# A change to a kernel

A Trainium2 kernel in raw Bass. Each change is traced through the code before it is run; then its result is given, and at the end why.

## The inputs

From the reference program:

~~~python
kernel_name = 'mk_gnn_ffn_d2_gnn_r32_44c3b0'
~~~

The reference program's inputs, by name, type and shape:

~~~text
x: float32 [3125, 256]
src: int32 [53125]
dst: int32 [53125]
edge_attr_64: float32 [53125, 64]
L0_gnn_Wq: float32 [256, 256]
L0_gnn_Wk: float32 [256, 256]
L0_gnn_Wv: float32 [256, 256]
L0_gnn_We: float32 [64, 8]
L0_gnn_Wo: float32 [256, 256]
L0_gnn_bo: float32 [256]
L0_ffn_W1: float32 [256, 1024]
L0_ffn_b1: float32 [1024]
L0_ffn_Wg: float32 [1024, 8]
L0_ffn_bg: float32 [8]
L0_ffn_Wd: float32 [8, 1024, 256]
L0_ffn_bd: float32 [8, 256]
L1_gnn_W1: float32 [256, 256]
L1_gnn_W2: float32 [256, 256]
L1_gnn_b: float32 [256]
L1_ffn_Wr: float32 [256, 8]
L1_ffn_br: float32 [8]
L1_ffn_ln_g: float32 [8, 256]
L1_ffn_ln_b: float32 [8, 256]
L1_ffn_W1: float32 [8, 256, 1024]
L1_ffn_b1: float32 [8, 1024]
L1_ffn_W2: float32 [8, 1024, 256]
L1_ffn_b2: float32 [8, 256]
~~~

## The kernel

This version passes the check below. Parts that the changes do not touch are left out, as marked.

~~~python
from contextlib import ExitStack
import concourse.bass as bass
from concourse import mybir
F32 = mybir.dt.float32
BF16 = mybir.dt.bfloat16
I32 = mybir.dt.int32
ALU = mybir.AluOpType
ACT = mybir.ActivationFunctionType
AX = mybir.AxisListType
N_NODES, D = 3125, 256
N_EDGES, ED = 53125, 64
H, DH = 8, 32
X, C = 8, 1024
P = 125
T = N_NODES // P
G = 5
NG = T // G
E = 128
# ... lines 19 to 23 left out
GI = 4
GQ = 8
NK = J // G
# ... lines 27 to 33 left out
KD, KC = D // 128, C // 128
S = 128
# ... lines 36 to 40 left out
HALVES = ((0, 112), (112, P))
# ... lines 42 to 45 left out
        self.sem, self.n, self.base = sem, 0, 0
    def link(self, eng, ins):
        ins.then_inc(self.sem, 1)
        self.n += 1
        eng.wait_ge(self.sem, self.base + self.n)
# ... lines 51 to 55 left out
def build(nc, x, src, dst, edge_attr_64, L0_gnn_Wq, L0_gnn_Wk, L0_gnn_Wv, L0_gnn_We, L0_gnn_Wo, L0_gnn_bo,
          L0_ffn_W1, L0_ffn_b1, L0_ffn_Wg, L0_ffn_bg, L0_ffn_Wd, L0_ffn_bd, L1_gnn_W1, L1_gnn_W2, L1_gnn_b,
          L1_ffn_Wr, L1_ffn_br, L1_ffn_ln_g, L1_ffn_ln_b, L1_ffn_W1, L1_ffn_b1, L1_ffn_W2, L1_ffn_b2, out):
    top = ExitStack()
    def sb(ctx, name, shape, dt=F32):
        return ctx.enter_context(nc.sbuf_tensor(name, shape, dt))
# ... lines 62 to 65 left out
    def sem(name):
        return top.enter_context(nc.semaphore(name))
    def dram(name, shape, dt=F32):
        return nc.dram_tensor(name, shape, dt, kind="Internal").ap()
    def rows_of_tiles(a):
        return a.rearrange("(t p) d -> p t d", p=P)
    with top:
# ... lines 73 to 82 left out
        tok1 = dram("tok1", [N_NODES, D])
# ... lines 84 to 87 left out
        n_sb = n_rows[0:P]
# ... lines 89 to 91 left out
        before = sb(top, "before", [E, E])
        ones = sb(top, "ones", [128, 128])
        rank8 = sb(top, "rank8", [P, T, X])
# ... lines 95 to 106 left out
        logits = sb(top, "logits", [P, T, X])
        gate_b = sb(top, "gate_b", [P, X])
        gate = sb(top, "gate", [P, 2, T])
# ... lines 110 to 164 left out
        def sem0(name):
            sems0.append(nc.alloc_semaphore(name=name))
# ... lines 167 to 183 left out
        def sem1(name):
            sems1.append(nc.alloc_semaphore(name=name))
# ... lines 186 to 189 left out
        with ExitStack() as st:
# ... lines 191 to 336 left out
            def _(act):
# ... lines 338 to 354 left out
                def apply_norm(i):
                    act.wait_ge(s_rstd, i + 1)
                    for t in range(i * G, (i + 1) * G):
                        last = nc.scalar.activation(x0[:, t, :], x0[:, t, :], ACT.Identity, bias=shift0[:, t:t + 1],
                                                    scale=rstd0[:, t:t + 1])
                    last.then_inc(s_n0, 1)
                def fetch_normed(i):
                    act.wait_ge(s_tr0, i + 1)
                    for b in range(3):
                        n = min(4, G * KD - 4 * b)
                        at = i * G * KD + 4 * b
# ... lines 366 to 409 left out
            def _(pe):
# ... lines 411 to 427 left out
                def dst_row(t):
                    pe.wait_ge(s_rowe, t + 1)
                    at = sel[:, t * P:(t + 1) * P]
# ... lines 431 to 598 left out
        with ExitStack() as st:
# ... lines 600 to 639 left out
            def _(sp):
                def load_ea(i, g, tail):
                    at = bass.ds((i * GI * G + g * G) * ED, G * ED)
# ... lines 643 to 836 left out
            def _(v):
# ... lines 838 to 857 left out
                v.sem_inc(s_kt, GI)
                v.sem_inc(s_kfree, 3)
                k_onehots(0, K_SLOT[0], 0)
                for n in range(NK):
                    g, row, at = n % GI, qr[:, n % GQ], slice(n * G, (n + 1) * G)
# ... lines 863 to 866 left out
                    nc.vector.tensor_tensor(oh_hi[:, g], iota_row[:, 0:T].unsqueeze(1).to_broadcast([E, G, T]),
                                            hi[:, at].unsqueeze(2).to_broadcast([E, G, T]), ALU.is_equal).then_inc(s_oh, 1)
# ... lines 869 to 874 left out
                    nc.vector.tensor_reduce(dots[:, :, at].rearrange("p h u -> p u h"),
                                            row.rearrange("p u (h d) -> p u h d", h=H), AX.X, ALU.add).then_inc(s_free, 1)
# ... lines 877 to 879 left out
        qr_ctx.close()
        for s in sems0:
            nc.release_semaphore(s)
        x_sb = sb(top, "x_sb", [P, T, D])
# ... lines 884 to 891 stand in the diff
        w1 = sb(v_ctx, "w1_3", [128, KD, C])
# ... lines 893 to 899 stand in the diff
        with ExitStack() as st:
            fmax = sb(st, "fmax", [E, H, J])
            rmax = sb(st, "rmax", [E, H, J])
            sums = sb(st, "sums", [E, J, H])
# ... lines 904 to 923 left out
            def _(sp):
                for n in range(4):
                    sp.dma_start(dot[:, 2 * n:2 * n + 2, :], dot_rows[2 * n:2 * n + 2].rearrange("h (p j) -> p h j", p=E)).then_inc(s_dot[n], 16)
                sp.wait_ge(s_next, 1)
                sp.dma_start(next_i[0:FULL - 1, :], dst[0:FULL * J].rearrange("(p j) -> p j", p=FULL)[1:FULL, 0:1],
                             allow_slow_non_contiguous=True).then_inc(s_next, 16)
                sp.dma_start(next_i[FULL - 1:FULL, :], dst[FULL * J:FULL * J + 1].rearrange("(p j) -> p j", p=1),
                             allow_slow_non_contiguous=True).then_inc(s_next, 16)
# ... lines 932 to 988 left out
            def _(v):
# ... lines 990 to 1019 left out
                nc.vector.tensor_scalar(carry_on[:], carry_on[:], key[:, 1:2], None, ALU.is_equal).then_inc(s_cont, 1)
                v.wait_ge(s_rowsT, 1)
# ... lines 1022 to 1031 left out
                nc.vector.tensor_tensor(ext[:, 3, 0:E - 1], ext[:, 1, 1:E], gap[:, 2, 1:E], ALU.add).then_inc(s_lr, 1)
                v.wait_ge(s_lrT, 1)
# ... lines 1034 to 1039 left out
                for h in range(H):
                    nc.vector.tensor_tensor(rmax[:, h, :], score[:, h, :], rmax[:, h, :], ALU.subtract).then_inc(s_m, 1)
                for h in range(H):
                    v.wait_ge(s_ex, h + 1)
                    last = nc.vector.tensor_tensor_scan(sums[:, :, h], same[:], fmax[:, h, :], 0.0, ALU.mult, ALU.add)
                last.then_inc(s_sums, 1)
                v.wait_ge(s_xback, 48)
                link(nc.vector.tensor_tensor(x_sb[:], x_sb[:], bo[:].unsqueeze(1).to_broadcast([P, T, D]), ALU.add))
                v.wait_ge(s_over, 1)
# ... lines 1049 to 1058 stand in the diff
        s_lgT, s_res, s_fold = sem2("logits_turned"), sem2("residual_ready"), sem2("fold_made")
        s_tok = [sem(f"tokens{n}_stored") for n in range(2)]
        s_base = [sem(f"residual{n}_stored") for n in range(2)]
        HALF = (313, 312)
        with ExitStack() as st:
# ... lines 1064 to 1076 left out
            def _(sp):
                for n, rows in enumerate((sum0, sum1)):
                    sp.dma_start(rows[N_NODES:N_NODES + 2 * S], x[0:2 * S]).then_inc(s_base[n], 16)
                with sp.Fori(0, NG) as i:
# ... lines 1081 to 1084 left out
                    for a, b in HALVES:
                        sp.dma_start(rows_of_tiles(tok0)[a:b, bass.ds(i * G, G), :], n_sb[a:b, bass.ds(i * G, G), :])\
                          .then_inc(s_tok[0], 16)
# ... lines 1088 to 1142 left out
            def _(act):
# ... lines 1144 to 1146 left out
                def gelus(i):
# ... lines 1148 to 1153 left out
                    for n in range(2 * KC):
                        m, f = n // 2, n % 2
                        act.wait_ge(s_h3, i * 2 * KC + n + 1)
                        nc.scalar.activation(hT[:, m, f * HALF[0]:f * HALF[0] + HALF[f]], psH[:, n % 2, 0:HALF[f]], ACT.Gelu,
                                             bias=b1_0[:, m:m + 1]).then_inc(s_ge3, 1)
                def keep_logits(i):
                    for f in range(2):
                        act.wait_ge(s_lg3, i * 2 + f + 1)
                        at = i * G * P + f * HALF[0]
                        nc.scalar.activation(logitsT[:, at:at + HALF[f]], psH[:, f, 0:HALF[f]], ACT.Copy).then_inc(s_lg3e, 1)
# ... lines 1164 to 1173 left out
            def _(pe):
# ... lines 1175 to 1207 left out
                def gate_logits(i):
                    pe.wait_ge(s_ge3, (i + 1) * 2 * KC)
                    for f in range(2):
                        for m in range(KC):
                            at = 32 * (m % 4)
# ... lines 1213 to 1238 left out
        v_ctx.close()
        def route(name, picks, n_blocks, done, ahead):
            s_pick, s_cum, s_onehot, s_map, s_iota, s_places, s_inblk, s_apart, s_onehot_act = (sem(name + n) for n in (
                "_picked", "_counted", "_one_hots", "_mapped", "_iota", "_places", "_in_blocks", "_slots_apart", "_one_hots_by_act"))
            s_gates, s_gturn, s_gkept, s_gst = (sem(name + n) for n in (
                "_gates_ready", "_gates_turned", "_gates_kept", "_gates_stored"))
# ... lines 1245 to 1256 stand in the diff
                step = sb(st, name + "step", [P, X, T])
                full = sb(st, name + "full", [P, X, T])
                nblk = sb(st, name + "nblk", [P, 3, X])
                slot_f = sb(st, name + "slot_f", [P, picks, T])
                slot_i = sb(st, name + "slot_i", [P, picks, T], I32)
                blk_i = sb(st, name + "blk_i", [P, picks, T], I32)
                blk_f = sb(st, name + "blk_f", [P, picks, T])
                at_f = sb(st, name + "at_f", [P, picks, T])
# ... lines 1265 to 1286 left out
                gate_t = sb(st, name + "gate_t", [picks * T, P])
                block = st.enter_context(nc.Block(no_gpsimd_drain=True))
# ... lines 1289 to 1295 stand in the diff
                    sp.dma_start(gate_rows[0:picks * N_NODES].rearrange("(n p) a -> n (p a)", p=P), gate_t[:]).then_inc(s_gst, 16)
                    sp.wait_ge(s_gst, 16)
                @block.gpsimd
                def _(pool):
# ... lines 1300 to 1306 left out
                    nc.gpsimd.iota(t_num[:], pattern=[[T, picks], [1, T]], base=0, channel_multiplier=0,
# ... lines 1308 to 1310 left out
                    for s in done:
# ... lines 1312 to 1319 stand in the diff
                        act.wait_ge(s_inblk, k + 1)
                        nc.scalar.activation(named[:, k, :, 0, :], in_block[:, k], ACT.Copy, scale=p_num[:, 0:1]).then_inc(s_onehot_act, 1)
                    if picks == 1:
                        name_rows(0)
                    k = picks - 1
# ... lines 1325 to 1330 left out
                    nc.scalar.activation(in_slot[:, k, by_act.start:T, :], far[:, by_act.start:T, :], ACT.Relu, bias=ones[0:P, 0:1],
                                         scale=-1.0).then_inc(s_onehot_act, 1)
# ... lines 1333 to 1335 left out
                def _(pe):
                    pe.wait_ge(s_pick, 3)
# ... lines 1338 to 1343 left out
                    for k in range(picks):
# ... lines 1345 to 1347 left out
                        for t in range(T):
                            last = nc.tensor.matmul(psM[0:S, 0:2 * n_blocks], in_slot[:, k, t, :],
                                                    named[:, k, t].rearrange("p a b -> p (a b)"),
                                                    start=(k == 0 and t == 0), stop=(k == picks - 1 and t == T - 1))
                    last.then_inc(s_map, 1)
                @block.vector
                def _(v):
                    link = lambda ins: dve_order.link(v, ins)
# ... lines 1356 to 1384 stand in the diff
                    link(nc.vector.tensor_copy(tot[:].rearrange("p t e -> p (t e)"), psN[0:P, T * X:2 * T * X]))
# ... lines 1386 to 1388 left out
                    link(nc.vector.tensor_tensor(full[:], run[:, T - 1, :].unsqueeze(2).to_broadcast([P, X, T]), step[:], ALU.is_gt))
                    link(nc.vector.tensor_reduce(nblk[:, 0, :], full[:], AX.X, ALU.add))
                    link(nc.vector.tensor_tensor_scan(nblk[:, 1, :], one_row[:, 0:X], nblk[:, 0, :], 0.0, ALU.mult, ALU.add))
                    link(nc.vector.tensor_tensor(nblk[:, 2, :], nblk[:, 1, :], nblk[:, 0, :], ALU.subtract))
# ... lines 1393 to 1406 left out
                    for k in range(picks):
                        link(nc.vector.tensor_tensor(in_block[:, k], over_n(blk_f, k, n_blocks), over_t(row_b, n_blocks), ALU.is_equal))
                        v.sem_inc(s_inblk, 1)
# ... lines 1410 to 1436 left out
        def experts(name, n_blocks, tok, s_tok, total, s_base, W1, W2, b2, own_w1):
# ... lines 1438 to 1445 left out
            with ExitStack() as st:
# ... lines 1447 to 1521 left out
                def _(act):
                    act.sem_inc(s_ge, 2)
                    with act.Fori(0, turns) as t:
                        for s in range(2):
                            for m in range(KC):
                                if m % (KC // 2) == 0:
                                    act.wait_ge(s_h, (t * 2 + s) * 2 + 5 + m // (KC // 2))
                                last = nc.scalar.activation(hT[s][:, m, :], psH[s][:, m * 128:(m + 1) * 128], ACT.Gelu,
                                                            bias=par[s][:, m:m + 1] if own_w1 else b1_0[:, m:m + 1])
# ... lines 1531 to 1590 left out
                def _(v):
                    def fetch_rows(t, s, order):
                        b = t * 2 + s
                        if own_w1:
                            e = v.value_load(block_e[0:1, order], min_val=0, max_val=X - 1)
                            v.wait_ge(s_ge, b + 1)
                            v.sem_inc(carrier, 1)
                            dve_order.link(v, nc.vector.tensor_copy(par[s][:], exp_flat[:, bass.ds(e * npar, npar)]))
                        v.wait_ge(s_tr, b + 3)
                        if own_w1:
                            for k in range(KD):
                                last = nc.vector.tensor_scalar(xT[s][:, k, :], psT[:, s, k * 128:(k + 1) * 128],
                                                               par[s][:, KC + k:KC + k + 1],
                                                               par[s][:, KC + KD + k:KC + KD + k + 1], ALU.mult, ALU.add)
                        else:
                            last = nc.vector.tensor_copy(xT[s][:].rearrange("p k c -> p (k c)"), psT[:, s, 0:KD * 128])
                        last.then_inc(s_xT, 1)
                    def fetch_output(t, s, slot_used=True):
                        b = t * 2 + s
                        if slot_used:
                            v.wait_ge(s_yst[s], t * 16)
                            v.sem_inc(carrier, 1)
                        if own_w1:
                            v.wait_ge(s_w2[s], (t + 1) * 16)
                            v.sem_inc(carrier, 1)
                        v.wait_ge(s_y, b + 1)
                        v.sem_inc(carrier, 1)
                        dve_order.link(v, nc.vector.tensor_tensor(yr[s][:], psY[:, s, 0:D], b2r[s][:], ALU.add))
                        v.sem_inc(s_ye, 1)
                        v.wait_ge(s_gate[s], (t + 1) * 16)
                        v.sem_inc(carrier, 1)
                        nc.vector.tensor_scalar(yr[s][:], yr[s][:], gate_s[s][:, 0:1], None, ALU.mult).then_inc(s_yg, 1)
                    v.sem_inc(s_ye, 2)
# ... lines 1624 to 1628 left out
                    with v.Fori(1, turns - 1) as t:
                        dve_order.turn(t - 1, 4 if own_w1 else 2)
                        for s in range(2):
                            fetch_rows(t + 1, s, bass.ds(t * 2 + s + 2, 1))
# ... lines 1633 to 1636 left out
        route("r0", 1, NB0, sems2, False)
        for s in sems2:
            nc.release_semaphore(s)
# ... lines 1640 to 1648 stand in the diff
            sq6 = sb(st, "sq6", [P, T])
            scale6 = sb(st, "scale6", [P, T])
            shift6 = sb(st, "shift6", [P, T])
            block = st.enter_context(nc.Block(no_gpsimd_drain=True))
            PARTS6 = (slice(0, 3), slice(3, NG))
# ... lines 1654 to 1678 left out
            def _(act):
                for i in range(NG - 1):
                    act.wait_ge(s_mv6, 1 if i < PARTS6[0].stop else 2)
                    for t in range(i * G, (i + 1) * G):
                        last = nc.scalar.activation(yt[:, t, :], x_sb[:, t, :], ACT.Identity, bias=shift6[:, t:t + 1],
                                                    scale=scale6[:, t:t + 1])
                    last.then_inc(s_f6, 1)
            @block.sync
            def _(sp):
                for i in range(NG):
                    tiles = slice(i * G, (i + 1) * G)
                    for a, b in HALVES:
                        sp.dma_start(x_sb[a:b, tiles, :], rows_of_tiles(sum0[0:N_NODES])[a:b, tiles, :]).then_inc(s_sum[i], 16)
# ... lines 1692 to 1705 left out
        PG = tuple(range(7, NK, 2))
# ... lines 1707 to 1710 left out
        s_chunk = [sem(f"f_chunk{n}_loaded") for n in range(AT)]
# ... lines 1712 to 1720 stand in the diff
            cols7 = sb(st, "cols7", [E, NP])
# ... lines 1722 to 1726 left out
            def sums(n, u):
                return psA[:, n % 2, u * D:(u + 1) * D]
# ... lines 1729 to 1765 left out
            def _(v):
                link = lambda ins: dve_order.link(v, ins)
                def rest(m):
                    _, whole, part = piece(m)
# ... lines 1770 to 1772 left out
                def low_part(m):
                    _, whole, part = piece(m)
# ... lines 1775 to 1816 left out
            def _(act):
                def high_part(m):
                    rows, whole, part = piece(m)
# ... lines 1820 to 1824 left out
                    nc.scalar.activation(whole, rows, ACT.Copy).then_inc(s_hi7, 1)
                def middle_part(m):
                    _, whole, part = piece(m)
                    act.wait_ge(s_rest7, m + 1)
                    nc.scalar.activation(part[1], whole, ACT.Copy).then_inc(s_mid7, 1)
                def widen(k):
                    if k >= CR:
                        act.wait_ge(s_named7, k - CR + 1)
                    nc.scalar.activation(col_wide[:, k % CR, :], cols7[:, k:k + 1].to_broadcast([E, P]), ACT.Copy).then_inc(s_colb, 1)
# ... lines 1834 to 1841 left out
                for n in range(NK):
                    if n in PG:
# ... lines 1844 to 1848 left out
                        nc.scalar.activation(fr[:, n % GI, G - 1, :], psP[:, k % 2, 0:D], ACT.Copy).then_inc(s_pek7, 1)
                    if n >= GI:
                        act.wait_ge(s_accst, 16 * (n - GI + 1))
# ... lines 1852 to 1857 stand in the diff
                per = len(PIECES) // NG
                for i in range(NG):
                    if i >= AT:
                        sp.wait_ge(s_hi7, (i - AT + 1) * per)
                    for a, b in HALVES:
                        sp.dma_start(chunk[a:b, i % AT], rows_of_tiles(f_rows)[a:b, i * G:(i + 1) * G, :]).then_inc(s_chunk[i % AT], 16)
                for n in range(NK):
# ... lines 1865 to 1867 left out
                    sp.dma_start(to[:, n * G:(n + 1) * G, :], acc[:, n % GI]).then_inc(s_accst, 16)
                sp.wait_ge(s_accst, 16 * NK)
        s_w8, s_b8, s_carried, s_joined, s_scaled, s_g8, s_tr8, s_t8, s_e8, s_ef, s_sq8, s_n8, s_tr8n, s_t8n, s_lg8, s_lg8e = (sem(n) for n in (
            "w8_loaded", "bias8_loaded", "carry_done", "carry_joined", "rows8_scaled", "factors8_ready", "factors8_turned",
            "factors8T_ready", "e8_done", "e8_fetched", "squares8_done", "n8_ready", "n8_turned", "n8T_ready", "logits8_done",
# ... lines 1873 to 1896 stand in the diff
            psC = ps(st, "psC8", [128, 2, 512])
            PAIRS = ((0, 2), (2, 4), (4, G))
# ... lines 1899 to 1904 stand in the diff
                sp.dma_start(wg2[:], L1_gnn_W2.rearrange("(k p) d -> p k d", p=128)).then_inc(s_w8, 16)
                sp.dma_start(wr[:], L1_ffn_Wr.rearrange("(k p) d -> p k d", p=128)).then_inc(s_w8, 16)
                sp.dma_start(bn[:], L1_gnn_b.partition_broadcast(P)).then_inc(s_b8, 16)
                sp.dma_start(gate_b[:], L1_ffn_br.partition_broadcast(P)).then_inc(s_br, 16)
# ... lines 1909 to 1933 stand in the diff
                def join(i):
                    v.wait_ge(s_group[i], 2 * GATHER)
                    for m, (a, b) in enumerate(PAIRS):
                        n = i * 3 + m
                        v.wait_ge(s_carried, n + 1)
                        nc.vector.tensor_tensor(gr[:, i * G + a:i * G + b, :].rearrange("p u d -> p (u d)"),
                                                gr[:, i * G + a:i * G + b, :].rearrange("p u d -> p (u d)"),
                                                psC[0:P, n % 2, 0:(b - a) * D], ALU.add).then_inc(s_joined, 1)
                def factors(i):
# ... lines 1943 to 1946 left out
                    nc.vector.tensor_tensor(tile_s[:], n_sb[:, tiles, :], gr[:, tiles, :], ALU.add).then_inc(s_g8, 1)
                    nc.vector.tensor_tensor(tile_q[:], n_sb[:, tiles, :], gr[:, tiles, :], ALU.mult).then_inc(s_g8, 1)
                def embedding(i):
                    v.wait_ge(s_e8, i + 1)
                    for m, (a, b) in enumerate(PAIRS):
                        nc.vector.tensor_tensor(gr[:, i * G + a:i * G + b, :],
                                                psO[0:P, m, 0:(b - a) * D].rearrange("p (u d) -> p u d", d=D),
                                                bn[:].unsqueeze(1).to_broadcast([P, b - a, D]), ALU.add).then_inc(s_ef, 1)
                def leaky(i):
                    v.wait_ge(s_ef, (i + 1) * 3)
                    nc.vector.scalar_tensor_tensor(gr[:, i * G:(i + 1) * G, :], gr[:, i * G:(i + 1) * G, :], 0.01,
                                                   gr[:, i * G:(i + 1) * G, :], ALU.mult, ALU.max).then_inc(s_leaky, 1)
# ... lines 1959 to 1962 left out
                def residual(i):
# ... lines 1964 to 1967 left out
                    for t in range(i * G, (i + 1) * G):
                        last = nc.vector.bn_stats(stats8[:, t, :], x_sb[:, t, :])
                    link(last)
                    for t in range(i * G, (i + 1) * G):
                        last = nc.vector.bn_aggr(x_mv[:, t, :], stats8[:, t, :])
                    link(last)
# ... lines 1974 to 1992 stand in the diff
                factors(1)
# ... lines 1994 to 2000 left out
                lengths(tiles_of(one))
                residual(0)
                embedding(3)
# ... lines 2004 to 2028 stand in the diff
                    act.wait_ge(s_joined, (i + 1) * 3)
                    for t in range(i * G, (i + 1) * G):
                        last = nc.scalar.activation(gr[:, t, :], gr[:, t, :], ACT.Copy, scale=rsq_deg[:, t:t + 1])
                    last.then_inc(s_scaled, 1)
                def fetch_factor(i, n):
                    act.wait_ge(s_tr8, i * 2 + n + 1)
                    if i >= 2:
                        act.wait_ge(s_e8, i - 1)
                    fetch_turned((tS, tQ)[n][i % 2], psT).then_inc(s_t8, 1)
# ... lines 2038 to 2042 left out
                def fetch_rows(i):
                    act.wait_ge(s_tr8n, i + 1)
                    if i >= 2:
                        act.wait_ge(s_lg8, i - 1)
                    fetch_turned(tN[i % 2], psT).then_inc(s_t8n, 1)
                def keep_logits(i):
# ... lines 2049 to 2059 stand in the diff
                scale_rows(1)
                for i in range(NG - 1):
                    fetch_factor(i + 1, 0)
                    fetch_factor(i + 1, 1)
# ... lines 2064 to 2079 stand in the diff
            def _(pe):
                def carry(i):
                    for m, (a, b) in enumerate(PAIRS):
                        n = i * 3 + m
                        if n >= 2:
# ... lines 2085 to 2091 stand in the diff
                    if i or n:
                        pe.wait_ge(s_t8, i * 2 + n)
                    turn_tiles(pe, psT, (tile_s, tile_q)[n]).then_inc(s_tr8, 1)
                def products(i, tiles):
# ... lines 2096 to 2103 left out
                    if tiles.stop == G:
                        last.then_inc(s_e8, 1)
                def turn_rows(i):
                    pe.wait_ge(s_n8, i + 1)
                    if i:
                        pe.wait_ge(s_t8n, i)
                    else:
                        pe.wait_ge(s_t8, 2 * NG)
                    turn_tiles(pe, psT, gr[:, i * G:(i + 1) * G, :]).then_inc(s_tr8n, 1)
                def route_logits(i):
                    pe.wait_ge(s_t8n, i + 1)
                    if i >= 2:
                        pe.wait_ge(s_lg8e, i - 1)
                    for u in range(G):
                        for k in range(KD):
                            last = nc.tensor.matmul(psC[0:P, i % 2, u * X:(u + 1) * X], tN[i % 2][:, u * KD + k, :], wr[:, k, :],
                                                    start=(k == 0), stop=(k == KD - 1))
                    last.then_inc(s_lg8, 1)
# ... lines 2122 to 2126 left out
                for i in range(NG):
# ... lines 2128 to 2131 left out
                    if i + 1 < NG:
                        turn_factor(i + 1, 1)
# ... lines 2134 to 2148 stand in the diff
        with ExitStack() as st:
            block = st.enter_context(nc.Block(no_gpsimd_drain=True))
# ... lines 2151 to 2164 left out
def kernel(**inputs):
# ... lines 2166 to 2171 left out
    for name in _INS:
        a = _np.ascontiguousarray(inputs[name])
        arrays[f"in_{name}_dram"] = a
        args.append(nc.dram_tensor(f"in_{name}_dram", a.shape, _mybir.dt.from_np(a.dtype), kind="ExternalInput").ap())
    args.append(nc.dram_tensor("out_0_dram", (N_NODES, D), F32, kind="ExternalOutput").ap())
# ... lines 2177 to 2179 left out
~~~

## The check

Each version is built for the chip and then run in the instruction-level simulator with its race detector on. The run must end, and the outputs must be finite and agree with the reference within bounds. A version can fail by a data race, a semaphore race, a deadlock, NaN or inf, wrong values, a read of memory that it has not written, or a refusal by the build. The simulator fills memory that was never written with NaN and refuses most reads of bytes that still belong to an earlier tile.

## Change 1, to the kernel above

~~~diff
--- before.py
+++ after.py
@@ -884,8 +884,12 @@
         carry_on = sb(top, "carry_on", [E, T, P])
         over = sb(top, "over", [P, T, H])
         attn = sb(top, "attn", [P, T, H])
-        s_next, s_rows, s_cont = sem("next_loaded"), sem("heads_tails"), sem("carry_on_made")
-        s_rowsT, s_lr, s_lrT = (sem(n) for n in ("rows_turned", "reach_made", "reach_turned"))
+        sems2 = []
+        def sem2(name):
+            sems2.append(nc.alloc_semaphore(name=name))
+            return sems2[-1]
+        s_next, s_rows, s_cont = sem2("next_loaded"), sem2("heads_tails"), sem2("carry_on_made")
+        s_rowsT, s_lr, s_lrT = (sem2(n) for n in ("rows_turned", "reach_made", "reach_turned"))
         v_ctx = ExitStack()
         v_sb = sb(v_ctx, "v_sb", [P, T, D])
         wo = sb(v_ctx, "wo", [128, KD, D])
@@ -893,7 +897,7 @@
         wg = sb(v_ctx, "wg", [128, KC, X])
         s_w3 = sem("w3_loaded")
         den = sb(v_ctx, "den", [E, T, H])
-        s_wv, s_v0, s_v0e = sem("v_w_loaded"), sem("v0_done"), sem("v0_fetched")
+        s_wv, s_v0, s_v0e = sem("v_w_loaded"), sem2("v0_done"), sem2("v0_fetched")
         s_dot = [sem(f"dots{n}_loaded") for n in range(4)]
         s_xback, s_targets, s_m, s_ex, s_sums, s_sumst, s_over = (sem(n) for n in (
             "x_back", "targets_ready", "shifted", "exp_done", "sums_ready", "sums_stored", "over_done"))
@@ -1049,10 +1053,6 @@
                 link(nc.vector.tensor_copy(over[:].rearrange("p t h -> p (t h)"), psO[0:P, 0:T * H]))
         for s in sems1:
             nc.release_semaphore(s)
-        sems2 = []
-        def sem2(name):
-            sems2.append(nc.alloc_semaphore(name=name))
-            return sems2[-1]
         s_agg, s_trA, s_tA, s_trB, s_tB, s_o3, s_n3, s_kept3, s_h3, s_ge3, s_lg3, s_lg3e = (sem2(n) for n in (
             "agg_ready", "agg_turned", "aggT_ready", "n3_turned", "n3T_ready", "o3_done", "n3_ready", "n3_kept",
             "h3_done", "gelu3_done", "logits3_done", "logits3_kept"))
@@ -1245,12 +1245,14 @@
             by_act = range(0, T) if picks == 2 else range(16, T)
             by_dve = range(0, by_act.start)
             with ExitStack() as st:
-                e3 = sb(st, name + "e3", [P, T, X])
-                prob = sb(st, name + "prob", [P, T, X])
-                work = sb(st, name + "work", [P, T, X])
-                pick = sb(st, name + "pick", [P, 2, T, X])
-                both = sb(st, name + "both", [P, T, X])
-                col = sb(st, name + "col", [P, 4, T])
+                if picks == 1:
+                    prob = sb(st, name + "prob", [P, T, X])
+                    work = sb(st, name + "work", [P, T, X])
+                    pick = sb(st, name + "pick", [P, 2, T, X])
+                    both = sb(st, name + "both", [P, T, X])
+                    col = sb(st, name + "col", [P, 4, T])
+                else:
+                    prob, work, pick, both, col = prob8, work8, pick8, both8, col8
                 tot = sb(st, name + "tot", [P, T, X])
                 run = sb(st, name + "run", [P, T, X])
                 one_row = sb(st, name + "ones", [P, T])
@@ -1289,7 +1291,15 @@
                 @block.sync
                 def _(sp):
                     if ahead:
-                        for e in range(X):
+                        for i in range(NG):
+                            if i < OWN_ACT:
+                                sp.wait_ge(s_own, i + 1)
+                            else:
+                                sp.wait_ge(s_ownv, i + 1 - OWN_ACT)
+                            for a, b in HALVES:
+                                sp.dma_start(rows_of_tiles(tok1)[a:b, i * G:(i + 1) * G, :], n_sb[a:b, i * G:(i + 1) * G, :])\
+                                  .then_inc(s_tok[1], 16)
+                        for e in range(AHEAD8, X):
                             sp.dma_start(w2_all[:, e * KC:(e + 1) * KC, :], L1_ffn_W2[e].rearrange("(k p) d -> p k d", p=128))\
                               .then_inc(s_w2_all, 16)
                     sp.wait_ge(s_gkept, 1)
@@ -1312,8 +1322,9 @@
                         pool.sem_clear(s)
                 @block.scalar
                 def _(act):
-                    act.wait_ge(s_pick, 1)
-                    nc.scalar.activation(prob[:], work[:], ACT.Exp).then_inc(s_pick, 1)
+                    if picks == 1:
+                        act.wait_ge(s_pick, 1)
+                        nc.scalar.activation(prob[:], work[:], ACT.Exp).then_inc(s_pick, 1)
                     act.wait_ge(s_gturn, 1)
                     nc.scalar.activation(gate_t[:], psG[0:picks * T, 0:P], ACT.Copy).then_inc(s_gkept, 1)
                     def name_rows(k):
@@ -1356,29 +1367,22 @@
                     over_e = lambda c: col[:, c, :].unsqueeze(2).to_broadcast([P, T, X])
                     link(nc.vector.memset(one_row[:], 1.0))
                     link(nc.vector.tensor_scalar(p_num[:], node_f[:, 0:1], 1.0, None, ALU.add))
-                    link(nc.vector.tensor_tensor(logits[:], logits[:], gate_b[:].unsqueeze(1).to_broadcast([P, T, X]), ALU.add))
-                    link(nc.vector.tensor_reduce(col[:, 0, :], logits[:], AX.X, ALU.max))
-                    nc.vector.tensor_tensor(work[:], logits[:], over_e(0), ALU.subtract).then_inc(s_pick, 1)
-                    v.wait_ge(s_pick, 2)
-                    link(nc.vector.tensor_reduce(col[:, 0, :], prob[:], AX.X, ALU.add))
-                    link(nc.vector.reciprocal(col[:, 0, :], col[:, 0, :]))
-                    link(nc.vector.tensor_tensor(prob[:], prob[:], over_e(0), ALU.mult))
-                    for k in range(picks):
-                        link(nc.vector.tensor_reduce(gate[:, k, :], prob[:], AX.X, ALU.max))
-                        link(nc.vector.tensor_tensor(work[:], prob[:], gate[:, k, :].unsqueeze(2).to_broadcast([P, T, X]),
-                                                     ALU.is_equal))
+                    if picks == 1:
+                        link(nc.vector.tensor_tensor(logits[:], logits[:], gate_b[:].unsqueeze(1).to_broadcast([P, T, X]), ALU.add))
+                        link(nc.vector.tensor_reduce(col[:, 0, :], logits[:], AX.X, ALU.max))
+                        nc.vector.tensor_tensor(work[:], logits[:], over_e(0), ALU.subtract).then_inc(s_pick, 1)
+                        v.wait_ge(s_pick, 2)
+                        link(nc.vector.tensor_reduce(col[:, 0, :], prob[:], AX.X, ALU.add))
+                        link(nc.vector.reciprocal(col[:, 0, :], col[:, 0, :]))
+                        link(nc.vector.tensor_tensor(prob[:], prob[:], over_e(0), ALU.mult))
+                        link(nc.vector.tensor_reduce(gate[:, 0, :], prob[:], AX.X, ALU.max))
+                        link(nc.vector.tensor_tensor(work[:], prob[:], gate[:, 0, :].unsqueeze(2).to_broadcast([P, T, X]), ALU.is_equal))
                         link(nc.vector.tensor_tensor(work[:], work[:], rank8[:], ALU.mult))
                         link(nc.vector.tensor_reduce(col[:, 1, :], work[:], AX.X, ALU.max))
-                        link(nc.vector.tensor_tensor(pick[:, k], rank8[:], over_e(1), ALU.is_equal))
-                        if k + 1 < picks:
-                            link(nc.vector.scalar_tensor_tensor(prob[:], pick[:, k], -2.0, prob[:], ALU.mult, ALU.add))
-                    if picks == 2:
-                        nc.vector.tensor_tensor(both[:], pick[:, 0], pick[:, 1], ALU.add).then_inc(s_pick, 1)
-                        link(nc.vector.tensor_tensor(col[:, 2, :], gate[:, 0, :], gate[:, 1, :], ALU.add))
-                        link(nc.vector.reciprocal(col[:, 2, :], col[:, 2, :]))
-                        link(nc.vector.tensor_tensor(gate[:], gate[:], col[:, 2, :].unsqueeze(1).to_broadcast([P, 2, T]), ALU.mult))
+                        link(nc.vector.tensor_tensor(pick[:, 0], rank8[:], over_e(1), ALU.is_equal))
+                        nc.vector.tensor_copy(both[:], pick[:, 0]).then_inc(s_pick, 1)
                     else:
-                        nc.vector.tensor_copy(both[:], pick[:, 0]).then_inc(s_pick, 1)
+                        v.sem_inc(s_pick, 3)
                     v.sem_inc(s_gates, 1)
                     v.wait_ge(s_cum, 1)
                     v.wait_ge(s_iota, 6)
@@ -1640,9 +1644,8 @@
         experts("m0", NB0, tok0, s_tok[0], sum0, s_base[0], L0_ffn_W1, L0_ffn_Wd, L0_ffn_bd, False)
         s_sum = [sem(f"sums{n}_loaded") for n in range(NG)]
         s_mv6, s_f6, s_f6d, s_f6st = sem("moments6_ready"), sem("f6_ready"), sem("f6_last_ready"), sem("f6_stored")
-        n6_ctx = ExitStack()
-        mv6 = sb(n6_ctx, "mv6", [P, T, 2])
-        inv_dev6 = sb(n6_ctx, "inv_dev6", [P, T])
+        mv6 = sb(top, "mv6", [P, T, 2])
+        inv_dev6 = sb(top, "inv_dev6", [P, T])
         with ExitStack() as st:
             yt = sb(st, "yt6", [P, T, D])
             stats6 = sb(st, "stats6", [P, T, 6])
@@ -1712,9 +1715,9 @@
         s_hi7, s_rest7, s_mid7, s_lo7 = (sem(n) for n in ("f_high", "f_rest", "f_middle", "f_low"))
         s_cols7, s_colb, s_named7 = sem("sources_float"), sem("sources_wide"), sem("sources_on_all")
         s_oh7, s_pe7, s_pek7 = sem("onehots7_made"), sem("rows7_by_pe"), sem("rows7_by_pe_kept")
-        acc_ctx = n6_ctx
-        acc = sb(acc_ctx, "acc7", [E, GI, G, D])
+        carry_row = sb(top, "carry_row", [E, D])
         with ExitStack() as st:
+            acc = sb(st, "acc7", [E, GI, G, D])
             fr = sb(st, "fr", [E, GI, G, D])
             chunk = sb(st, "f_chunk", [P, AT, G, D])
             f_part = sb(st, "f_part", [P, 3, T, D], BF16)
@@ -1852,6 +1855,7 @@
                     act.wait_ge(s_acc, n + 2)
                     nc.scalar.activation(acc[:, n % GI].rearrange("p u d -> p (u d)"), psA[:, n % 2, 0:G * D], ACT.Copy)\
                       .then_inc(s_kept7, 1)
+                nc.scalar.activation(carry_row[:], sums(NK - 1, G - 1), ACT.Copy)
             @block.sync
             def _(sp):
                 to = run_rows.rearrange("(p j) d -> p j d", p=E)
@@ -1873,24 +1877,36 @@
             "logits8_kept"))
         s_ownv, s_leaky = sem("own_norm_by_vector"), sem("leaky_done")
         s_br, s_own, s_inv = sem("router_bias_loaded"), sem("own_norm_done"), sem("own_deviations_ready")
+        prob8, work8, both8 = (sb(top, name, [P, T, X]) for name in ("prob8", "work8", "both8"))
+        pick8 = sb(top, "pick8", [P, 2, T, X])
+        col8 = sb(top, "col8", [P, 3, T])
+        warm8 = sb(top, "warm8", [P, 1])
+        s_top8, s_dev8 = sem("exponents8"), sem("deviations8_ready")
+        w2_all = sb(top, "w2_all", [128, X * KC, D])
+        s_w2_all = sem("w2_all_loaded")
+        AHEAD8 = X // 2
         with ExitStack() as st:
+            spare8 = w2_all[:, AHEAD8 * KC:X * KC, :].rearrange("p m d -> p (m d)")
+            turned8 = lambda n: spare8[:, n * G * KD * P:(n + 1) * G * KD * P].rearrange("p (n c) -> p n c", c=P)
             wg1 = sb(st, "wg1", [128, KD, D])
             wg2 = sb(st, "wg2", [128, KD, D])
             wr = sb(st, "wr", [128, KD, X])
             bn = sb(st, "bn", [P, D])
             gr_rows = sb(st, "gr", [E, T, D])
             gr = gr_rows[0:P]
-            tile_s = sb(st, "tile_s", [P, G, D])
+            at8 = 4 * G * KD * P
+            tile_s = spare8[0:P, at8:at8 + G * D].rearrange("p (u d) -> p u d", d=D)
             tile_q = sb(st, "tile_q", [P, G, D])
-            junk = sb(st, "junk8", [P, G, D])
+            junk = spare8[0:P, at8 + G * D:at8 + 2 * G * D].rearrange("p (u d) -> p u d", d=D)
             stats8 = sb(st, "stats8", [P, T, 6])
             x_mv = sb(st, "x_mv", [P, T, 2])
             sq = sb(st, "sq", [P, T])
             inv_len = sb(st, "inv_len", [P, T])
             inv_dev = sb(st, "inv_dev", [P, T])
             inv_own = sb(st, "inv_own", [P, T])
-            tS = [sb(st, f"tS8_{n}", [128, G * KD, P]) for n in range(2)]
-            tQ = [sb(st, f"tQ8_{n}", [128, G * KD, P]) for n in range(2)]
+            shift8 = sb(st, "shift8", [P, T])
+            tS = [turned8(n) for n in range(2)]
+            tQ = [turned8(n) for n in range(2, 4)]
             tN = (tS[1], tQ[1])
             psT = ps(st, "psT8", [128, 3, 512])
             psO = ps(st, "psO8", [128, 3, 512])
@@ -1899,6 +1915,7 @@
             block = st.enter_context(nc.Block(no_gpsimd_drain=True))
             PARTS8 = ((0, 1), (2, 3), (4,))
             OWN_ACT = 2
+            TOPS8 = ((0, 1, 2), (3, 4))
             @block.sync
             def _(sp):
                 sp.dma_start(wg1[:], L1_gnn_W1.rearrange("(k p) d -> p k d", p=128)).then_inc(s_w8, 16)
@@ -1909,25 +1926,28 @@
                 sp.wait_ge(s_w8, 48)
                 sp.wait_ge(s_b8, 16)
                 sp.wait_ge(s_br, 16)
+                sp.wait_ge(s_e8, 1)
+                for e in range(AHEAD8):
+                    sp.dma_start(w2_all[:, e * KC:(e + 1) * KC, :], L1_ffn_W2[e].rearrange("(k p) d -> p k d", p=128))\
+                      .then_inc(s_w2_all, 16)
                 for i in range(NG):
                     sp.wait_ge(s_n8, i + 1)
                     for a, b in HALVES:
                         sp.dma_start(rows_of_tiles(sum1[0:N_NODES])[a:b, i * G:(i + 1) * G, :], x_sb[a:b, i * G:(i + 1) * G, :])\
                           .then_inc(s_base[1], 16)
-                for i in range(NG):
-                    if i < OWN_ACT:
-                        sp.wait_ge(s_own, i + 1)
-                    else:
-                        sp.wait_ge(s_ownv, i + 1 - OWN_ACT)
-                    for a, b in HALVES:
-                        sp.dma_start(rows_of_tiles(tok1)[a:b, i * G:(i + 1) * G, :], n_sb[a:b, i * G:(i + 1) * G, :])\
-                          .then_inc(s_tok[1], 16)
             @block.gpsimd
             def _(pool):
                 for t in range(T):
                     nc.gpsimd.indirect_dma_start(out=gr_rows[:, t, :], out_offset=None, in_=run_rows,
                                                  in_offset=bass.IndirectOffsetOnAxis(ap=end_i[:, t:t + 1], axis=0))\
                       .then_inc(s_group[t // G], 16)
+                pool.wait_ge(s_inv, 1)
+                for i in range(OWN_ACT, NG):
+                    tiles = slice(i * G, (i + 1) * G)
+                    pool.wait_ge(s_n8, i + 1)
+                    nc.gpsimd.tensor_tensor(n_sb[:, tiles, :], gr[:, tiles, :], inv_own[:, tiles].unsqueeze(2).to_broadcast([P, G, D]),
+                                            ALU.mult).then_inc(s_ownv, 1)
+                pool.wait_ge(s_ownv, NG - OWN_ACT)
             @block.vector
             def _(v):
                 link = lambda ins: dve_order.link(v, ins)
@@ -1974,19 +1994,42 @@
                 def deviations(tiles):
                     link(nc.vector.tensor_scalar(sq[:, tiles], x_mv[:, tiles, 1], LN_EPS, None, ALU.add))
                     inverse_root(v, inv_dev[:, tiles], sq[:, tiles], root_t[:, tiles])
+                    nc.vector.scalar_tensor_tensor(shift8[:, tiles], x_mv[:, tiles, 0], -1.0, inv_dev[:, tiles], ALU.mult, ALU.mult)\
+                      .then_inc(s_dev8, 1)
                 def own_deviations(tiles):
                     link(nc.vector.tensor_tensor(sq[:, tiles], inv_dev[:, tiles], inv_dev[:, tiles], ALU.mult))
                     link(nc.vector.tensor_tensor(sq[:, tiles], sq[:, tiles], x_mv[:, tiles, 1], ALU.mult))
                     link(nc.vector.tensor_scalar(sq[:, tiles], sq[:, tiles], LN_EPS, None, ALU.add))
                     inverse_root(v, inv_own[:, tiles], sq[:, tiles], root_t[:, tiles])
                     v.sem_inc(s_inv, 1)
-                def router_rows(i):
-                    for t in range(i * G, (i + 1) * G):
-                        last = nc.vector.tensor_scalar(gr[:, t, :], x_sb[:, t, :], x_mv[:, t, 0:1], inv_dev[:, t:t + 1],
-                                                       ALU.subtract, ALU.mult)
-                    last.then_inc(s_n8, 1)
                 def tiles_of(part):
                     return slice(part[0] * G, (part[-1] + 1) * G)
+                def top_two(n, part):
+                    at = tiles_of(part)
+                    size = at.stop - at.start
+                    wide = lambda a: a.unsqueeze(2).to_broadcast([P, size, X])
+                    prob, work, both = prob8[:, at], work8[:, at], both8[:, at]
+                    v.wait_ge(s_lg8e, part[-1] + 1)
+                    link(nc.vector.tensor_tensor(logits[:, at], logits[:, at], gate_b[:].unsqueeze(1).to_broadcast([P, size, X]), ALU.add))
+                    link(nc.vector.tensor_reduce(col8[:, 0, at], logits[:, at], AX.X, ALU.max))
+                    nc.vector.tensor_tensor(work, logits[:, at], wide(col8[:, 0, at]), ALU.subtract).then_inc(s_top8, 1)
+                    v.wait_ge(s_top8, 2 * n + 2)
+                    link(nc.vector.tensor_reduce(col8[:, 0, at], prob, AX.X, ALU.add))
+                    link(nc.vector.reciprocal(col8[:, 0, at], col8[:, 0, at]))
+                    link(nc.vector.tensor_tensor(prob, prob, wide(col8[:, 0, at]), ALU.mult))
+                    for k in range(2):
+                        link(nc.vector.tensor_reduce(gate[:, k, at], prob, AX.X, ALU.max))
+                        link(nc.vector.tensor_tensor(work, prob, wide(gate[:, k, at]), ALU.is_equal))
+                        link(nc.vector.tensor_tensor(work, work, rank8[:, at], ALU.mult))
+                        link(nc.vector.tensor_reduce(col8[:, 1, at], work, AX.X, ALU.max))
+                        link(nc.vector.tensor_tensor(pick8[:, k, at], rank8[:, at], wide(col8[:, 1, at]), ALU.is_equal))
+                        if k == 0:
+                            link(nc.vector.scalar_tensor_tensor(prob, pick8[:, k, at], -2.0, prob, ALU.mult, ALU.add))
+                    link(nc.vector.tensor_tensor(both, pick8[:, 0, at], pick8[:, 1, at], ALU.add))
+                    link(nc.vector.tensor_tensor(col8[:, 2, at], gate[:, 0, at], gate[:, 1, at], ALU.add))
+                    link(nc.vector.reciprocal(col8[:, 2, at], col8[:, 2, at]))
+                    link(nc.vector.tensor_tensor(gate[:, :, at], gate[:, :, at], col8[:, 2, at].unsqueeze(1).to_broadcast([P, 2, size]),
+                                                 ALU.mult))
                 join(0)
                 factors(0)
                 join(1)
@@ -2004,25 +2047,19 @@
                 leaky(3)
                 residual(1)
                 deviations(tiles_of(one))
-                router_rows(0)
-                router_rows(1)
                 lengths(tiles_of(two))
                 embedding(4)
                 leaky(4)
                 residual(2)
                 residual(3)
                 deviations(tiles_of(two))
-                router_rows(2)
-                router_rows(3)
                 lengths(tiles_of(three))
                 residual(4)
                 deviations(tiles_of(three))
-                router_rows(4)
                 own_deviations(slice(0, T))
-                for t in range(OWN_ACT * G, T):
-                    last = nc.vector.tensor_scalar(n_sb[:, t, :], gr[:, t, :], inv_own[:, t:t + 1], None, ALU.mult)
-                    if t % G == G - 1:
-                        last.then_inc(s_ownv, 1)
+                v.wait_ge(s_br, 16)
+                for n, part in enumerate(TOPS8):
+                    top_two(n, part)
             @block.scalar
             def _(act):
                 def scale_rows(i):
@@ -2049,11 +2086,20 @@
                     act.wait_ge(s_lg8, i + 1)
                     nc.scalar.activation(logits[:, i * G:(i + 1) * G, :].rearrange("p u e -> p (u e)"), psC[0:P, i % 2, 0:G * X], ACT.Copy)\
                       .then_inc(s_lg8e, 1)
+                def router_rows(i):
+                    act.wait_ge(s_dev8, i // 2 + 1)
+                    for t in range(i * G, (i + 1) * G):
+                        last = nc.scalar.activation(gr[:, t, :], x_sb[:, t, :], ACT.Identity, bias=shift8[:, t:t + 1], scale=inv_dev[:, t:t + 1])
+                    last.then_inc(s_n8, 1)
                 def own_norm(i):
                     act.wait_ge(s_inv, 1)
                     for t in range(i * G, (i + 1) * G):
                         last = nc.scalar.activation(n_sb[:, t, :], gr[:, t, :], ACT.Copy, scale=inv_own[:, t:t + 1])
                     last.then_inc(s_own, 1)
+                def exponents(n):
+                    at = slice(TOPS8[n][0] * G, (TOPS8[n][-1] + 1) * G)
+                    act.wait_ge(s_top8, 2 * n + 1)
+                    nc.scalar.activation(prob8[:, at], work8[:, at], ACT.Exp).then_inc(s_top8, 1)
                 scale_rows(0)
                 fetch_factor(0, 0)
                 fetch_factor(0, 1)
@@ -2064,16 +2110,27 @@
                     if i + 2 < NG:
                         scale_rows(i + 2)
                     squares(i)
+                router_rows(0)
+                router_rows(1)
                 fetch_rows(0)
                 squares(NG - 1)
-                for i in range(1, 4):
-                    fetch_rows(i)
-                    keep_logits(i - 1)
+                nc.scalar.activation(warm8[:], ones[0:P, 0:1], ACT.Exp)
+                fetch_rows(1)
+                keep_logits(0)
+                router_rows(2)
+                router_rows(3)
+                fetch_rows(2)
+                keep_logits(1)
+                fetch_rows(3)
+                router_rows(4)
+                keep_logits(2)
+                fetch_rows(4)
+                exponents(0)
+                own_norm(0)
                 keep_logits(3)
-                fetch_rows(4)
-                for i in range(OWN_ACT):
-                    own_norm(i)
+                own_norm(1)
                 keep_logits(4)
+                exponents(1)
                 act.wait_ge(s_own, OWN_ACT)
                 act.wait_ge(s_lg8e, NG)
             @block.tensor
@@ -2085,7 +2142,7 @@
                             pe.wait_ge(s_joined, n - 1)
                         for u in range(a, b):
                             last = nc.tensor.matmul(psC[0:P, n % 2, (u - a) * D:(u - a + 1) * D], carry_on[:, i * G + u, :],
-                                                    acc[:, GI - 1, G - 1, :], start=True, stop=True)
+                                                    carry_row[:], start=True, stop=True)
                         last.then_inc(s_carried, 1)
                 def turn_factor(i, n):
                     pe.wait_ge(s_g8, i * 2 + n + 1)
@@ -2134,15 +2191,15 @@
                     if i + 2 < NG:
                         carry(i + 2)
                 turn_rows(0)
-                for i in range(NG):
-                    if i + 1 < NG - 1:
-                        turn_rows(i + 1)
-                    if i == NG - 1:
-                        turn_rows(i)
-                    route_logits(i)
-        acc_ctx.close()
-        w2_all = sb(top, "w2_all", [128, X * KC, D])
-        s_w2_all = sem("w2_all_loaded")
+                turn_rows(1)
+                route_logits(0)
+                route_logits(1)
+                turn_rows(2)
+                turn_rows(3)
+                route_logits(2)
+                turn_rows(4)
+                route_logits(3)
+                route_logits(4)
         route("r1", 2, NB1, (), True)
         experts("m1", NB1, tok1, s_tok[1], sum1, s_base[1], L1_ffn_W1, L1_ffn_W2, L1_ffn_b2, True)
         s_out = sem("out_stored")
~~~

### Trace

1. The hunks in order.
   - Nine semaphores (`s_next` to `s_lrT`, `s_v0`, `s_v0e`) move from `sem` to `sem2`, and `sems2` is defined earlier.
   - `route` keeps its own `prob`, `work`, `pick`, `both`, `col` only for `picks == 1`; r1 takes `prob8` and the rest. The Exp and top-pick code is guarded, and r1 does `v.sem_inc(s_pick, 3)`.
   - The tok1 stores move into r1's sync stream, followed by w2 loads for e = 4..7.
   - `mv6` and `inv_dev6` go to `top`, `acc` goes into block 7, and ACT adds a copy into `carry_row`.
   - `w2_all` is allocated before block 8, and its second half backs `tile_s`, `junk`, `tS`, `tQ`.
   - Sync loads e = 0..3 in block 8. Pool takes own-norm groups 2..4, ACT takes `router_rows`, DVE takes `top_two`. The tail orders of ACT and PE change, and `carry` reads `carry_row`.

2. Semaphore move. Could a moved semaphore be needed after release? The printed users of `s_next` and `s_cont` are in block 2. r0 is called with `done=sems2`, Pool runs `pool.sem_clear(s)` over that list, and the release follows the call. The same list object holds the nine, so they are zeroed before reuse. The peak count before the release of `sems1` is unchanged, because `sem` allocated them at the same place.

3. `s_pick` in r1. PE waits for 3. DVE adds 3 in one step, and ACT's wait and increment are gone for picks 2, so the sum still reaches 3. r0 keeps DVE, ACT, DVE as 1, 2, 3. `both8` and `gate` come from linked DVE instructions of the previous block. `col8` has three rows against four before; the printed uses are indices 0, 1 and 2. Lines 1393 to 1406 are left out, so no fourth use can be shown.

4. Spare region. Half of `w2_all` is 4·8·256 = 8192 floats. Each turned buffer is 5·2·125 = 1250 floats, and four take 0..4999. `tile_s` takes 5000..6279 and `junk` takes 6280..7559, inside 8192. Do the w2 loads touch it? Block 8 loads e = 0..3, chunks 0..31, while the spare covers chunks 32..63. The loads of e = 4..7 are issued in r1's block, after block 8 ends. The e loads keep their order and total 8·16 on `s_w2_all`. The slices are contiguous, so the rearrangements keep a plain partition dimension.

5. `carry_row`. The old operand was `acc[:, GI-1, G-1, :]`, the last slot of the last group. ACT filled `acc[:, n % GI]` from `psA[:, n % 2, 0:G*D]`, and the new copy reads `psA[:, (NK-1) % 2, 4*D:5*D]`, the same bytes, after `act.wait_ge(s_acc, n + 2)` at n = NK-1. The value is therefore equal. Is the write complete when PE reads it? The copy has no increment and no later wait, and the reader is in the next Block. The option `no_gpsimd_drain=True` removes only GpSimd's drain at the block's end, which leaves ACT's; the Trainium skill's PSUM page says that a drain waits for the engine to go fully idle. The following block's PE instruction is behind it if the block's end also holds PE until ACT has drained. This closes on the block's drain, with less certainty than a semaphore would give.

6. `router_rows` on ACT. Do its inputs exist? `deviations` writes `inv_dev`, then `shift8`, incrementing `s_dev8`; earlier `bn_stats` and `bn_aggr` are linked. Waits are i//2+1: groups 0 and 1 wait for 1, groups 2 and 3 for 2, group 4 for 3. The DVE parts are (0,1), (2,3), (4), so they match. The formula is x·r − mean·r, the same normalisation. `squares(0..3)` precede `router_rows(0)` on ACT, and `squares(4)` precedes `router_rows(4)`; `router_rows` waits for `s_dev8`, which DVE raises after its waits for `s_sq8`, so the overwrite of `gr` follows those reads.

7. Deadlock by hand.
   - ACT `router_rows(0)` needs `s_dev8` 1; DVE reaches it after `leaky(3)` and `residual(1)`. PE's `turn_rows(0)` needs `s_n8` 1 and `s_t8` 10. ACT `fetch_rows(0)` gives `s_t8n` 1, so `turn_rows(1)` runs, and ACT `squares(4)` needs `leaky(4)`, which needs earlier PE products and ACT's earlier `squares(0..3)`.
   - ACT `fetch_rows(1)` gives 2, and PE `route_logits(0)` and `(1)` run. `keep_logits(0)` makes `s_lg8e` 1. `router_rows(2)` and `(3)` need `s_dev8` 2, with no need for later ACT work visible.
   - `fetch_rows(2)` needs `s_tr8n` 3 and `s_lg8` 1. `turn_rows(3)` needs `s_t8n` 3. `fetch_rows(3)` makes 4, and `route_logits(2)` needs `s_lg8e` 1. `router_rows(4)` needs `s_dev8` 3, whose `squares(4)` is already issued.
   - `turn_rows(4)` needs `s_n8` 5 and `s_t8n` 4. `keep_logits(2)` makes 3, then `fetch_rows(4)`. `exponents(0)` needs `s_top8` 1, and DVE's `top_two(0)` needs `s_lg8e` 3, already given. `route_logits(3)` needs `s_lg8e` 2, `route_logits(4)` needs 3. `keep_logits(4)` gives 5, `top_two(1)` makes `s_top8` 3, and `exponents(1)` makes 4. The chain ends.

8. `s_top8` takes 1 (DVE), 2 (ACT), 3 (DVE after its wait for 2), 4 (ACT). No wait can be met by another increment. `gate_b` is covered by `v.wait_ge(s_br, 16)`. Shapes are [P,15,8] and [P,10,8], with `gate[:, :, at]` against a [P,2,size] broadcast.

9. Own norm. Pool multiplies `gr` by broadcast `inv_own` into `n_sb`, all SBUF float32, which is legal for GpSimd. It waits for `s_inv` 1 and `s_n8` 3, 4, 5. The `factors` reads of `n_sb` incremented `s_g8`, which PE passed before it raised the `s_tr8` that ACT waits for ahead of `router_rows`, so `s_n8` orders them. Does ACT's `own_norm(0)` read its own `gr` write too early? `fetch_rows(0)` waited for `s_tr8n` 1, which PE gives only after `s_n8` 1; `own_norm(1)` has the same through 2. Pool ends with a wait for `s_ownv` 3, covering the missing drain.

10. tok1 stores. r1's sync waits for `s_own` 1, 2 and `s_ownv` 1, 2, 3, and adds the same 10·16 to `s_tok[1]`. `n_sb` remains allocated. `experts` still receives `s_tok[1]`; its wait lies in omitted lines.

11. Space. Block 8 gains 64 KiB for `w2_all`, about 4.3 KB of routing buffers and `carry_row`, and loses 20 KB of `acc` and 30 KB of turned, `tile_s` and `junk` buffers. Experts m1 grows by about 6 KB. The total cannot be formed from the printed allocations.

12. Forecast: no certain fault appears. The riskiest new access is PE's read of `carry_row`, closed by the end of block 7, where ACT drains, if that end also holds PE. The remaining doubts are space and a hidden fourth `col` row. A pass is the likelier result.

Verdict before the run: it passes the check (chance of passing: 75 in 100).

### Result

The version passed the check.

## Why change 1 passed

A near version failed with a data race:

~~~text
RaceCondition: Single-core race (core 0)
READ(gr) without proper synchronization with prior op WRITE(gr) which is Activation instruction #1387, but this READ is only synchronized with Activation instructions through #1377.
Prior Instruction I-22524 : ACT Activation out=[dt.float32@gr_set+3584:[[6400, 125], [1, 256]]] in=[dt.float32@x_sb_set+3584:[[6400, 125], [1, 256]], dt.float32@shift8_set+14:[[25, 125], [1, 1]], dt.float32@inv_dev_set+14:[[25, 125], [1, 1]], 0] func=ActivationFunctionType.Identity  update:S[n8_ready]++1
[cut]
~~~

From that version to this one:

~~~diff
--- before.py
+++ after.py
@@ -1945,4 +1945,5 @@
                 for i in range(OWN_ACT, NG):
                     tiles = slice(i * G, (i + 1) * G)
+                    pool.wait_ge(s_n8, i + 1)
                     nc.gpsimd.tensor_tensor(n_sb[:, tiles, :], gr[:, tiles, :], inv_own[:, tiles].unsqueeze(2).to_broadcast([P, G, D]),
                                             ALU.mult).then_inc(s_ownv, 1)
~~~

The easiest place to break was Pool's new own-norm. Change 1 moves the write of `gr` for the router from DVE to ACT (`router_rows`), and moves the product for groups 2 to 4 to Pool, which reads the same `gr`. Before, both were DVE code. Now writer and reader are different engines.

`pool.wait_ge(s_inv, 1)` covers DVE's `inv_own`, but not ACT's writes of `gr` for groups 2 to 4. DVE raises `s_inv` after `own_deviations`, without waiting for ACT's `router_rows` of groups 2 to 4. What orders the read is `pool.wait_ge(s_n8, i + 1)`: ACT attaches `last.then_inc(s_n8, 1)` to the last row of each group, so the values 3, 4 and 5 mean that groups 2, 3 and 4 are written.

The near version lacks exactly that line. Its message names an ACT Identity write at `gr_set+3584`. Since 3584 = 14·256, this is t = 14, the last tile of group 2, and it updates `n8_ready`. The reader was synchronized only through Activation #1377, not #1387. The message does not print the reading instruction; with the one-line difference it is likely Pool's `tensor_tensor` for i = 2. The rule, that a cross-engine read must be synchronized with the producer's write, comes from the message and from the Trainium skill's overview of independent engines. Behaviour on a chip is not run.

The trace in hindsight. The forecast was right. Step 9 decided it by listing Pool's waits for `s_n8` 3, 4 and 5, but it used them for the earlier `n_sb` reads and never asked who writes the `gr` that Pool reads. Step 12 then ranked `carry_row` as the riskiest access.

Step 1 is false in "Nine semaphores", and step 2 in "the nine": six from `s_next` to `s_lrT` plus `s_v0` and `s_v0e` make eight.

Step 5 rested on a guess about what `no_gpsimd_drain=True` leaves in place, and on the unprinted `J` for the last slot. Steps 3, 10 and 11 left the fourth `col` row, the token wait and space open. The pass settles these for the build and simulator only.

To carry over. When a change moves a producer and its consumer from one engine onto two, check that the consumer's wait covers that producer's last write of each group, as `s_n8`, attached to that write, does here. A wait for another operand, here `s_inv` for `inv_own`, does not cover it where, as here for groups 2 to 4, the signalling engine neither made that write nor waited for it.
